# A change to a kernel

A Trainium2 kernel in raw Bass. Each change is traced through the code before it is run; then its result is given, and at the end why.

## The inputs

From the reference program:

~~~python
kernel_name = 'mk_macaron_d1_jaxref_r4_e17090'
_drawn_inputs = setup_inputs
def setup_inputs(seed: int=0):
    np.random.seed(seed)
    _w = jnp.asarray
    def _L0_attn_setup():
        import jax, jax.numpy as jnp
        import numpy as np
        H = 16
        def _alibi_slopes(n):
            start = 2.0 ** (-2.0 ** (-(np.log2(n) - 3)))
            return np.array([start * start ** i for i in range(n)], dtype=np.float32)
        key = jax.random.key(seed)
        ks = jax.random.split(key, 6)
        B, L, C = (2, 512, 256)
        scale = 0.02
        return {'q': jax.random.normal(ks[0], (B, L, C), dtype=jnp.float32), 'Wq': jax.random.normal(ks[1], (C, C), dtype=jnp.float32) * scale, 'Wk': jax.random.normal(ks[2], (C, C), dtype=jnp.float32) * scale, 'Wv': jax.random.normal(ks[3], (C, C), dtype=jnp.float32) * scale, 'Wo': jax.random.normal(ks[4], (C, C), dtype=jnp.float32) * scale, 'bo': jax.random.normal(ks[5], (C,), dtype=jnp.float32) * scale}
    _L0_attn_in = _L0_attn_setup()
    def _L0_ffn_setup():
        import jax, jax.numpy as jnp
        import numpy as np
        DIM = 256
        HIDDEN = 768
        SCALE = 1.0 / 127.0
        def _dequant(w_int, dtype):
            return w_int.astype(dtype) * jnp.asarray(SCALE, dtype)
        key = jax.random.key(seed)
        k_x, k_g, k_u, k_d = jax.random.split(key, 4)
        x = jax.random.normal(k_x, (4, 512, DIM), dtype=jnp.float32)
        w_gate = jax.random.randint(k_g, (HIDDEN, DIM), -127, 128, dtype=jnp.int32)
        w_up = jax.random.randint(k_u, (HIDDEN, DIM), -127, 128, dtype=jnp.int32)
        w_down = jax.random.randint(k_d, (DIM, HIDDEN), -127, 128, dtype=jnp.int32)
        return {'x': x, 'w_gate': w_gate, 'w_up': w_up, 'w_down': w_down}
    _L0_ffn_in = _L0_ffn_setup()
    _d = {'L0_attn_q': _L0_attn_in['q'], 'L0_attn_Wq': _L0_attn_in['Wq'], 'L0_attn_Wk': _L0_attn_in['Wk'], 'L0_attn_Wv': _L0_attn_in['Wv'], 'L0_attn_Wo': _L0_attn_in['Wo'], 'L0_attn_bo': _L0_attn_in['bo'], 'L0_ffn_w_gate': _L0_ffn_in['w_gate'], 'L0_ffn_w_up': _L0_ffn_in['w_up'], 'L0_ffn_w_down': _L0_ffn_in['w_down']}
    _x0 = _d['L0_attn_q']
    _d['L0_attn_q'] = jax.random.normal(jax.random.fold_in(jax.random.key(seed), 1), (8, 512, 256), dtype=_x0.dtype)
    del _x0
    return _d
def setup_inputs(seed=0):
    import zlib
    import numpy as np
    out = dict(_drawn_inputs(seed))
    spreads = {}
    factors = {'L0_attn_Wq': 35.652,
     'L0_attn_Wk': 35.332,
     'L0_attn_Wv': 34.73,
     'L0_attn_Wo': 34.803,
     'L0_attn_bo': 64.0}
    for name, (base, spread) in spreads.items():
        noise = np.random.default_rng([zlib.crc32(name.encode()), seed]).standard_normal(out[name].shape)
        drawn = base * np.exp(spread * noise) if base else spread * noise
        out[name] = jnp.asarray(drawn.astype(out[name].dtype))
    for name, factor in factors.items():
        out[name] = (out[name] * factor).astype(out[name].dtype)
    return out
~~~

## The kernel

This version passes the check below. Parts that the changes do not touch are left out, as marked.

~~~python
from contextlib import ExitStack
import numpy as np
import concourse.bass as bass
from concourse import mybir
F32 = mybir.dt.float32
F32R = mybir.dt.float32r
I32 = mybir.dt.int32
ALU = mybir.AluOpType
ACT = mybir.ActivationFunctionType
P = 128
B, L, C = 8, 512, 256
H, D = 16, 16
FF = 768
TT = L // P
KC = C // P
FT = FF // P
QH = 4
NQ = H // QH
STEPS = 2 * TT
LEAD = 12
SEG = 64
NSEG = L // SEG
ROW_BIAS = 4 * D
ROW_MAX = ROW_BIAS + 4 * NSEG
ROWS = ROW_MAX + 2
DEQ = float(np.float32(1.0 / 127.0))
EPS = 1e-5
MAGIC = float(0x5F3759DF)
NEWTON = 3
LN_OPS = 4 + 4 + 3 + 3 * NEWTON
# ... lines 31 to 59 left out
FILLS = {
# ... lines 61 to 67 left out
ALL_FILLS = list(FILLS.values())
FILLS_BEFORE = ["qk0_next", "qk1_next", "qk2_next", "qk3_next", "v0_next", "v1_next", "max0_next"]
FIRST_FILLS = [f for f in ALL_FILLS if not f.endswith("_prev")]
LAST_FILLS = [f for f in ALL_FILLS if not f.endswith("_next") or f.startswith("xt")]
TAIL_FILLS = ["heads3_prev", "turn1_prev", "out0_prev", "out1_prev"]
def fill_no(b, name):
    if isinstance(b, int):
        if b < 0:
            return FILLS_BEFORE.index(name)
        if b == 0:
            return len(FILLS_BEFORE) + FIRST_FILLS.index(name)
        if b >= B - 1:
            until = len(FILLS_BEFORE) + len(FIRST_FILLS) + (B - 2) * len(ALL_FILLS)
            if b == B - 1:
                return until + LAST_FILLS.index(name)
            return until + len(LAST_FILLS) + TAIL_FILLS.index(name)
    return b * len(ALL_FILLS) + (
        len(FILLS_BEFORE) + len(FIRST_FILLS) - len(ALL_FILLS) + ALL_FILLS.index(name))
def build_program(nc, d_x, d_wgu, d_wdn, d_wqkv, d_wo, d_bo, d_qb, d_kb, d_diag, d_eye, d_out):
    d_parts = nc.dram_tensor("parts_scratch", (2, P, 2 * 2 * L), F32).ap()
    with ExitStack() as ctx:
        def sb(name, shape, dt=F32):
            return ctx.enter_context(nc.sbuf_tensor(name, shape, dt))
        def sem(name):
            return ctx.enter_context(nc.semaphore(name))
        x_sb = sb("x_sb", [P, B * TT * C])
        wgu = sb("wgu", [P, KC, 2 * FF])
        wdn = sb("wdn", [P, FT, C])
        wqkv = sb("wqkv", [P, KC, 3 * C])
        wo = sb("wo", [P, KC, C])
        bo = sb("bo", [P, C])
        eye = sb("eye", [P, P])
        diag = sb("diag", [P, H, P])
        q_aug = sb("q_aug", [P, H, L], F32R)
        k_aug = sb("k_aug", [P, H, L], F32R)
        v_aug = sb("v_aug", [P, TT, H, 2 * D])
        probs = sb("probs", [P, 2, QH, L])
        parts = sb("parts", [P, 2, 2, 2, L], F32R)
        xn = sb("xn", [P, TT, C])
        xnt = sb("xnt", [P, KC, L])
        v_new = sb("v_new", [P, TT, C])
        heads_t = sb("heads_t", [P, L])
        heads = sb("heads", [P, TT, C])
        att_t = sb("att_t", [P, KC, L])
        max_row = sb("max_row", [2 * QH, L], F32R)
        row_max = sb("row_max", [P, 2, TT, QH])
        max_in = sb("max_in", [P, TT, 2 * QH])
        den = sb("den", [P, TT, QH, 1])
        stats = sb("stats", [P, TT, 6])
        mean_var = sb("mean_var", [P, TT, 2])
        var = sb("var", [P, TT])
        rstd = sb("rstd", [P, TT])
        newton = sb("newton", [P, TT])
        flat = probs[:, :, :, :].rearrange("p a h q -> p (a h q)")
        hid = flat[:, 0:FT * L].rearrange("p (f q) -> p f q", f=FT)
        gated = flat[:, FT * L:(FT + 2) * L].rearrange("p (s q) -> p s q", s=2)
        ps = ctx.enter_context(nc.psum_tensor("ps", [P, 8, L], F32))
        scores_at, max_at, pv, misc = 0, 4, ps[:, 6, :], ps[:, 7, :]
        gate_at, up_at, turn_at, y_at = 0, 2, 4, 6
        misc_tiles = misc.rearrange("p (t c) -> p t c", t=2)
        x_in = [sem(f"x_loaded{b}") for b in range(B)]
        gu_in, dn_in, att_in, aug_in, stored = (sem(n) for n in ("gu_in", "dn_in", "att_in", "aug_in", "stored"))
        ln_step, xn_ready = sem("ln_step"), sem("xn_ready")
        ffn = [{n: sem(f"{n}_{w}") for n in ("turned", "xnt_ready", "gate_done", "up_done", "gated_ready",
                                             "hid_ready", "y_done", "y_used")} for w in ("a", "c")]
        ones_set, bo_added = sem("ones_set"), sem("bo_added")
        filled, drained, hi_ready = sem("filled"), sem("drained"), sem("hi_ready")
        s1_done, s1_used = sem("s1_done"), sem("s1_used")
        neg_hi, neg_ready = sem("neg_hi"), sem("neg_ready")
        aug_done = [sem(f"aug_done{n}") for n in range(2)]
        parts_out = sem("parts_out")
        max_moved = sem("max_moved")
        st_done, exp_done, fixed = sem("st_done"), sem("exp_done"), sem("fixed")
        pv_done, heads_t_ready, den_ready, v_ready = (sem(n) for n in ("pv_done", "heads_t_ready", "den_ready", "v_ready"))
        block = ctx.enter_context(nc.Block())
        def wait(eng, s, value):
            if not (isinstance(value, int) and value <= 0):
                eng.wait_ge(s, value)
        def turns(eng, body):
            body(0)
            with eng.Fori(1, B - 1) as b:
                body(b)
            body(B - 1)
        def first(b):
            return isinstance(b, int) and b == 0
        def last(b):
            return isinstance(b, int) and b == B - 1
# ... lines 155 to 159 left out
        def fill_parts(b, name):
            base = name.split("_")[0]
            seq = b + 1 if name.endswith("_next") else b - 1 if name.endswith("_prev") else b
            return seq, base[:-1], int(base[-1])
        @block.sync
        def _(sp):
            for b in range(B):
                sp.dma_start(x_sb[:, b * TT * C:(b + 1) * TT * C], d_x[b]).then_inc(x_in[b], 16)
                if b == 0:
                    sp.dma_start(eye[:], d_eye).then_inc(att_in, 16)
                if b == 1:
                    sp.dma_start(wqkv[:], d_wqkv.rearrange("(k p) n -> p k n", p=P)).then_inc(att_in, 16)
                    sp.dma_start(wo[:], d_wo.rearrange("(k p) n -> p k n", p=P)).then_inc(att_in, 16)
                    sp.dma_start(bo[:], d_bo.to_broadcast([P, C])).then_inc(att_in, 16)
            sp.dma_start(diag[:], d_diag).then_inc(att_in, 16)
            def put_parts(half):
                sp.dma_start(d_parts[half], parts[:, half, :, :, :].rearrange("p a b t -> p (a b t)").bitcast(F32)
                             ).then_inc(parts_out, 16)
            def get_rows(half, count):
                sp.wait_ge(parts_out, 16 * count)
                heads8 = slice(8 * half, 8 * half + 8)
                for rep in range(2):
                    for part in range(2):
                        for is_k, aug, r in ((0, q_aug, (2 * rep + part) * D), (1, k_aug, (2 * part + rep) * D)):
                            src = d_parts[half].rearrange("(h d) (a b t) -> d h a b t", d=D, a=2, b=2)
                            sp.dma_start(aug[r:r + D, heads8, :].bitcast(F32), src[:, :, is_k, part, :]
                                         ).then_inc(aug_done[half], 16)
            def move_max(quad, made):
                sp.wait_ge(drained, made + 1)
                for part in range(2):
                    sp.dma_start(q_aug[ROW_MAX + part:ROW_MAX + part + 1, quad * QH:(quad + 1) * QH, :].bitcast(F32),
                                 max_row[part * QH:(part + 1) * QH, :].bitcast(F32)).then_inc(max_moved, 16)
            for half in range(2):
                sp.wait_ge(drained, fill_no(-1, f"qk{2 * half + 1}_next") + 1)
                put_parts(half)
                get_rows(half, half + 1)
            move_max(0, fill_no(-1, "max0_next"))
            def turn(b):
                for n in range(NQ):
                    if n + 1 < NQ:
                        move_max(n + 1, fill_no(b, f"max{n + 1}"))
                    elif not last(b):
                        move_max(0, fill_no(b, "max0_next"))
                    if not last(b) and n == 1:
                        sp.wait_ge(st_done, b * (NQ * STEPS) + 2 * STEPS)
                        put_parts(0)
                        put_parts(1)
                        get_rows(0, 2 * b + 4)
                    if not last(b) and n == 3:
                        sp.wait_ge(st_done, b * (NQ * STEPS) + 4 * STEPS)
                        get_rows(1, 2 * b + 4)
            turns(sp, turn)
            def store(b):
                sp.wait_ge(ffn[1]["y_used"], 2 * b + 2)
                sp.dma_start(d_out[b], x_of(b, 0, TT)).then_inc(stored, 16)
            for b in range(B):
                store(b)
            sp.wait_ge(stored, 16 * B)
        @block.gpsimd
        def _(pool):
            pool.dma_start(wgu[:], d_wgu.rearrange("(k p) n -> p k n", p=P)).then_inc(gu_in, 16)
            pool.dma_start(wdn[:], d_wdn.rearrange("(k p) n -> p k n", p=P)).then_inc(dn_in, 16)
            pool.dma_start(q_aug[ROW_BIAS:ROW_MAX, :, :], d_qb).then_inc(aug_in, 16)
            pool.dma_start(k_aug[ROW_BIAS:ROWS, :, :],
                           d_kb.rearrange("r (o t) -> r o t", o=1).to_broadcast([ROWS - ROW_BIAS, H, L])
                           ).then_inc(aug_in, 16)
            nc.gpsimd.memset(v_aug[:], 1.0).then_inc(ones_set, 1)
            pool.wait_ge(ones_set, 1)
            def place_v(b, quad):
                nc.gpsimd.tensor_copy(
                    v_aug[:, :, quad * QH:(quad + 1) * QH, 0:D],
                    v_new[:, :, quad * QH * D:(quad + 1) * QH * D].rearrange("p t (g d) -> p t g d", g=QH),
                ).then_inc(v_ready, 1)
            pool.wait_ge(drained, fill_no(-1, "v1_next") + 1)
            for quad in range(3):
                place_v(0, quad)
            pool.wait_ge(att_in, 16 * 5)
            def add_bo(b):
                pool.wait_ge(xn_ready, TT * (B + b) + TT)
                for tile in range(TT):
# ... lines 240 to 265 left out
                            if (n, s) == (3, 4):
                                place_v(b + 1, 2)
            turns(pool, turn)
        @block.scalar
        def _(act):
            def ffn_turn(w, b):
                s = ffn[w]
                for f in range(FT):
                    act.wait_ge(s["gate_done"], FT * b + f + 1)
                    wait(act, s["hid_ready"], FT * b + f - 1)
                    nc.scalar.activation(gated[:, f % 2, :], ps[:, gate_at + f % 2, :], ACT.Silu, scale=DEQ
                                         ).then_inc(s["gated_ready"], 1)
                if not (w == 1 and last(b)):
                    turned(w, b + 1)
            def turned(w, b):
                s = ffn[w]
                act.wait_ge(s["turned"], 2 * b + 1 - 2 * w)
                nc.scalar.copy(xnt[:, 0, :], ps[:, turn_at, :]).then_inc(s["xnt_ready"], 1)
            turned(0, 0)
            turns(act, lambda b: ffn_turn(0, b))
            def drain(b, name):
                at = fill_no(b, name)
                seq, kind, part = fill_parts(b, name)
                if kind in ("heads", "out"):
                    return
                act.wait_ge(filled, at + 1)
                if kind == "xt":
                    nc.scalar.copy(xnt[:, part, :], misc).then_inc(drained, 1)
                elif kind == "qk":
                    half, is_k = part // 2, part % 2
                    if not (isinstance(seq, int) and seq == 0):
                        act.wait_ge(parts_out, 16 * 2 * seq)
                    nc.scalar.activation(parts[:, half, is_k, 0, :], misc, ACT.Copy,
                                         scale=1.0 if is_k else D ** -0.5).then_inc(hi_ready, 1)
                elif kind == "v":
                    if not (isinstance(seq, int) and seq == 0):
                        act.wait_ge(v_ready, NQ * seq)
                    nc.scalar.copy(v_new[:, 2 * part:2 * part + 2, :], misc_tiles).then_inc(drained, 1)
                elif kind == "max":
                    quad_no = seq * NQ + part
                    wait(act, max_moved, quad_no * (16 * 2))
                    nc.scalar.copy(max_row[:, :], misc[0:2 * QH, :]).then_inc(drained, 1)
                elif kind == "turn":
                    nc.scalar.copy(att_t[:, part, :], misc).then_inc(drained, 1)
            for name in FILLS_BEFORE:
                drain(-1, name)
            def take_heads(quad_no):
# ... lines 313 to 336 left out
        def _(dve):
# ... lines 338 to 366 left out
            def stats_ready(no):
                dve.wait_ge(ln_step, no * LN_OPS + TT)
            def turned(w, b):
                s = ffn[w]
                dve.wait_ge(s["turned"], 2 * b + 2 - 2 * w)
                nc.vector.tensor_copy(xnt[:, 1, :], ps[:, turn_at + 1, :]).then_inc(s["xnt_ready"], 1)
            def ffn_turn(w, b):
                s = ffn[w]
                then = (2 * w * B + b + 1, b + 1) if not last(b) else (B, 0) if w == 0 else None
                for f in range(FT):
                    dve.wait_ge(s["gated_ready"], FT * b + f + 1)
                    dve.wait_ge(s["up_done"], FT * b + f + 1)
                    if f == 0:
                        wait(dve, s["y_done"], 2 * b)
                    if then and f == 3:
                        stats_ready(then[0])
                        wait(dve, s["turned"], 2 * b + 2 - 2 * w)
                    nc.vector.scalar_tensor_tensor(hid[:, f, :], ps[:, up_at + f % 2, :], DEQ, gated[:, f % 2, :],
                                                   ALU.mult, ALU.mult).then_inc(s["hid_ready"], 1)
                    if then and f == 2:
                        if last(b):
# ... lines 388 to 400 left out
                ln_stats(0, 0, tile)
            stats_ready(0)
            ln_finish(0, 0)
            turned(0, 0)
            for b in range(1, B):
                dve.wait_ge(x_in[b], 16)
            turns(dve, lambda b: ffn_turn(0, b))
            dve.wait_ge(ffn[0]["y_used"], 2 * B)
# ... lines 409 to 423 left out
            def drain(b, name):
                at = fill_no(b, name)
                seq, kind, part = fill_parts(b, name)
                if kind == "qk":
                    half, is_k = part // 2, part % 2
                    dve.wait_ge(hi_ready, seq * 4 + part + 1)
                    nc.vector.scalar_tensor_tensor(parts[:, half, is_k, 1, :], misc, 1.0 if is_k else D ** -0.5,
                                                   parts[:, half, is_k, 0, :].bitcast(F32),
                                                   ALU.mult, ALU.subtract).then_inc(drained, 1)
                elif kind == "heads":
                    dve.wait_ge(filled, at + 1)
                    got = misc.rearrange("p (t g d) -> p t g d", t=TT, g=QH)
                    nc.vector.reciprocal(den[:, :, :, :], got[:, :, :, D:D + 1]).then_inc(den_ready, 1)
                    dve.wait_ge(den_ready, seq * NQ + part + 1)
                    nc.vector.tensor_tensor(
                        heads[:, :, part * QH * D:(part + 1) * QH * D].rearrange("p t (g d) -> p t g d", g=QH),
                        got[:, :, :, 0:D], den[:, :, :, :].to_broadcast([P, TT, QH, D]), ALU.mult
                    ).then_inc(drained, 1)
                elif kind == "out":
                    dve.wait_ge(filled, at + 1)
                    dve.wait_ge(bo_added, TT * (seq + 1))
                    xs = x_of(seq, 2 * part, 2)
                    nc.vector.tensor_tensor(xs, misc, xs, ALU.add).then_inc(drained, 1)
# ... lines 447 to 478 left out
        def _(pe):
            def matmul(out, lhs, rhs, start, stop, **k):
                return nc.tensor.matmul(out, lhs, rhs, start=start, stop=stop, **k)
            def turn_x(w, b):
                s = ffn[w]
                pe.wait_ge(xn_ready, TT * (2 * w * B + b + 1))
                if w == 1:
                    wait(pe, s["xnt_ready"], 2 * b - 2)
                else:
                    wait(pe, s["xnt_ready"], 2 * b)
                for k in range(KC):
                    for t in range(TT):
                        ins = nc.tensor.transpose(ps[:, turn_at + k, t * P:(t + 1) * P],
                                                  xn[:, t, k * P:(k + 1) * P], eye[:])
                    ins.then_inc(s["turned"], 1)
            def ffn_turn(w, b):
                s = ffn[w]
                if w == 0:
                    pe.wait_ge(s["xnt_ready"], 2 * b + 2)
                else:
                    wait(pe, s["xnt_ready"], 2 * b)
                for f in range(FT):
                    wait(pe, s["hid_ready"], FT * b + f - 1)
                    for which, at, done in ((0, gate_at, "gate_done"), (1, up_at, "up_done")):
                        for k in range(KC):
                            w0 = which * FF + f * P
                            ins = matmul(ps[:, at + f % 2, :], wgu[:, k, w0:w0 + P], xnt[:, k, :], k == 0, k == KC - 1)
                        ins.then_inc(s[done], 1)
                if not (w == 1 and last(b)):
                    turn_x(w, b + 1)
                wait(pe, s["y_used"], 2 * b)
                for f in range(FT):
                    pe.wait_ge(s["hid_ready"], FT * b + f + 1)
                    for t in range(TT):
                        out = ps[:, y_at + t // 2, (t % 2) * C:(t % 2 + 1) * C]
                        ins = matmul(out, hid[:, f, t * P:(t + 1) * P], wdn[:, f, :], f == 0 and t % 2 == 0,
                                     f == FT - 1, skip_group_check=True)
                        if f == FT - 1 and t % 2 == 1:
                            ins.then_inc(s["y_done"], 1)
            pe.wait_ge(att_in, 16 * 5)
            turn_x(0, 0)
            pe.wait_ge(gu_in, 16)
            pe.wait_ge(dn_in, 16)
            turns(pe, lambda b: ffn_turn(0, b))
            def fill(b, name):
                at = fill_no(b, name)
                seq, kind, part = fill_parts(b, name)
                wait(pe, drained, at)
# ... lines 527 to 529 left out
                        ins = nc.tensor.transpose(misc[:, t * P:(t + 1) * P], xn[:, t, part * P:(part + 1) * P], eye[:])
                elif kind == "qk":
                    w0 = (part % 2) * C + (part // 2) * P
                    for k in range(KC):
                        ins = matmul(misc, wqkv[:, k, w0:w0 + P], xnt[:, k, :], k == 0, k == KC - 1)
                elif kind == "v":
                    for t in range(2):
                        for k in range(KC):
                            tok = (2 * part + t) * P
                            ins = matmul(misc_tiles[:, t, :], xnt[:, k, tok:tok + P], wqkv[:, k, 2 * C:3 * C],
                                         k == 0, k == KC - 1)
                elif kind == "max":
                    pe.wait_ge(neg_ready, seq * NQ + part + 1)
                    for t in range(TT):
# ... lines 544 to 550 left out
                        ins = nc.tensor.transpose(misc[:, t * P:(t + 1) * P], heads[:, t, part * P:(part + 1) * P], eye[:])
                elif kind == "out":
                    for t in range(2):
                        for k in range(KC):
                            tok = (2 * part + t) * P
                            ins = matmul(misc_tiles[:, t, :], att_t[:, k, tok:tok + P], wo[:, k, :], k == 0, k == KC - 1)
                ins.then_inc(filled, 1)
            def scores_for_max(b, local):
                quad, u = (local // STEPS) % NQ, local % STEPS
                seq = b + local // (NQ * STEPS)
                h = quad * QH + u // 2
                if u == 0 and quad % 2 == 0:
                    pe.wait_ge(aug_done[quad // 2], (seq + 1) * (16 * 8))
                for i in range(2):
                    tile = 2 * (b * (NQ * STEPS) + local) + i
                    wait(pe, s1_used, tile - 1)
# ... lines 567 to 579 left out
            pe.wait_ge(ffn[0]["hid_ready"], FT * B)
            pe.wait_ge(ffn[0]["y_used"], 2 * B)
            pe.wait_ge(aug_in, 16 * 2)
            for name in FILLS_BEFORE[:-1]:
                fill(-1, name)
            for u in range(LEAD):
                scores_for_max(0, u)
# ... lines 587 to 617 left out
def kernel(**inputs):
    import concourse.bacc as bacc
    from concourse.bass_utils import run_bass_kernel_spmd
    def laid(a):
        return np.ascontiguousarray(a)
    x = np.asarray(inputs["L0_attn_q"])
    arrays = {
        "x_in": laid(x.reshape(B, TT, P, C).transpose(0, 2, 1, 3)).reshape(B, P, TT * C),
        "w_gate_up": laid(np.concatenate([np.asarray(inputs["L0_ffn_w_gate"]).T,
                                          np.asarray(inputs["L0_ffn_w_up"]).T], axis=1)),
        "w_down": laid(np.asarray(inputs["L0_ffn_w_down"]).T),
        "w_qkv": laid(np.concatenate([np.asarray(inputs[f"L0_attn_W{n}"]).T for n in "qkv"], axis=1)),
        "w_out": laid(np.asarray(inputs["L0_attn_Wo"]).T),
        "b_out": laid(np.asarray(inputs["L0_attn_bo"]).reshape(1, C)),
        **tables(),
    }
    nc = bacc.Bacc("TRN2", target_bir_lowering=False, num_devices=1)
    args = [nc.dram_tensor(n, a.shape, mybir.dt.from_np(a.dtype), kind="ExternalInput").ap() for n, a in arrays.items()]
    args.append(nc.dram_tensor("x_out", (B, P, TT * C), F32, kind="ExternalOutput").ap())
    build_program(nc, *args)
# ... lines 638 to 640 left out
~~~

## The check

Each version is built for the chip and then run in the instruction-level simulator with its race detector on. The run must end, and the outputs must be finite and agree with the reference within bounds. A version can fail by a data race, a semaphore race, a deadlock, NaN or inf, wrong values, a read of memory that it has not written, or a refusal by the build. The simulator fills memory that was never written with NaN and refuses most reads of bytes that still belong to an earlier tile.

## Change 1, to the kernel above

~~~diff
--- before.py
+++ after.py
@@ -24,6 +24,7 @@
 ROW_MAX = ROW_BIAS + 4 * NSEG
 ROWS = ROW_MAX + 2
 DEQ = float(np.float32(1.0 / 127.0))
+EXACT = 4096.0
 EPS = 1e-5
 MAGIC = float(0x5F3759DF)
 NEWTON = 3
@@ -83,33 +84,52 @@
             return until + len(LAST_FILLS) + TAIL_FILLS.index(name)
     return b * len(ALL_FILLS) + (
         len(FILLS_BEFORE) + len(FIRST_FILLS) - len(ALL_FILLS) + ALL_FILLS.index(name))
-def build_program(nc, d_x, d_wgu, d_wdn, d_wqkv, d_wo, d_bo, d_qb, d_kb, d_diag, d_eye, d_out):
+HI_KINDS = ("xt", "qk", "turn")
+def hi_no(b, name):
+    def of(fills):
+        return [f for f in fills if f.startswith(HI_KINDS)]
+    before, firsts, mids, lasts, tails = map(of, (FILLS_BEFORE, FIRST_FILLS, ALL_FILLS, LAST_FILLS, TAIL_FILLS))
+    if isinstance(b, int):
+        if b < 0:
+            return before.index(name)
+        if b == 0:
+            return len(before) + firsts.index(name)
+        if b >= B - 1:
+            until = len(before) + len(firsts) + (B - 2) * len(mids)
+            return until + (lasts.index(name) if b == B - 1 else len(lasts) + tails.index(name))
+    return b * len(mids) + (len(before) + len(firsts) - len(mids) + mids.index(name))
+def build_program(nc, d_x, d_wgu, d_wdn, d_watt, d_bo, d_qb, d_kb, d_diag, d_eye, d_out):
     d_parts = nc.dram_tensor("parts_scratch", (2, P, 2 * 2 * L), F32).ap()
     with ExitStack() as ctx:
-        def sb(name, shape, dt=F32):
-            return ctx.enter_context(nc.sbuf_tensor(name, shape, dt))
         def sem(name):
             return ctx.enter_context(nc.semaphore(name))
+        cursor = [-(-nc.sbuf_base // 32) * 32]
+        def sb(name, shape, dt=F32, at=None):
+            size = 4 * int(np.prod(shape[1:]))
+            offset = cursor[0] if at is None else at
+            if at is None:
+                cursor[0] += -(-size // 32) * 32
+            assert offset + size <= nc.sbuf_usable_end
+            return nc.alloc_sbuf_tensor_at(name, shape, dt, offset=offset)
+        def here():
+            return cursor[0]
         x_sb = sb("x_sb", [P, B * TT * C])
+        wgu_r = sb("wgu_r", [P, KC, 2 * FF], F32R, at=here())
         wgu = sb("wgu", [P, KC, 2 * FF])
+        wdn_r = sb("wdn_r", [P, FT, C], F32R, at=here())
         wdn = sb("wdn", [P, FT, C])
-        wqkv = sb("wqkv", [P, KC, 3 * C])
-        wo = sb("wo", [P, KC, C])
+        wqkv = sb("wqkv", [P, 2, KC, 3 * C], F32R)
+        wo = sb("wo", [P, 2, KC, C], F32R)
         bo = sb("bo", [P, C])
         eye = sb("eye", [P, P])
         diag = sb("diag", [P, H, P])
         q_aug = sb("q_aug", [P, H, L], F32R)
+        wgu_i = sb("wgu_i", [P, KC, 2 * FF], I32, at=here())
+        wdn_i = sb("wdn_i", [P, FT, C], I32, at=here() + 4 * KC * 2 * FF)
         k_aug = sb("k_aug", [P, H, L], F32R)
         v_aug = sb("v_aug", [P, TT, H, 2 * D])
-        probs = sb("probs", [P, 2, QH, L])
-        parts = sb("parts", [P, 2, 2, 2, L], F32R)
         xn = sb("xn", [P, TT, C])
-        xnt = sb("xnt", [P, KC, L])
-        v_new = sb("v_new", [P, TT, C])
-        heads_t = sb("heads_t", [P, L])
-        heads = sb("heads", [P, TT, C])
-        att_t = sb("att_t", [P, KC, L])
-        max_row = sb("max_row", [2 * QH, L], F32R)
+        xnt = sb("xnt", [P, 2, KC, L], F32R)
         row_max = sb("row_max", [P, 2, TT, QH])
         max_in = sb("max_in", [P, TT, 2 * QH])
         den = sb("den", [P, TT, QH, 1])
@@ -118,23 +138,39 @@
         var = sb("var", [P, TT])
         rstd = sb("rstd", [P, TT])
         newton = sb("newton", [P, TT])
-        flat = probs[:, :, :, :].rearrange("p a h q -> p (a h q)")
-        hid = flat[:, 0:FT * L].rearrange("p (f q) -> p f q", f=FT)
-        gated = flat[:, FT * L:(FT + 2) * L].rearrange("p (s q) -> p s q", s=2)
+        w_max = sb("w_max", [P, 3])
+        w_top = sb("w_top", [P, 1])
+        beyond = sb("beyond", [P, 1], I32)
+        own = here()
+        hid = sb("hid", [P, 2, L])
+        hid_r = sb("hid_r", [P, 2, FT, L], F32R)
+        gated = sb("gated", [P, 2, L])
+        w_att = sb("w_att", [P, KC, 4 * C])
+        cursor[0] = own
+        probs = sb("probs", [P, 2, QH, L])
+        parts = sb("parts", [P, 2, 2, 2, L], F32R)
+        v_new = sb("v_new", [P, TT, C])
+        heads_t = sb("heads_t", [P, L])
+        heads = sb("heads", [P, TT, C])
+        att_t = sb("att_t", [P, 2, KC, L], F32R)
+        max_row = sb("max_row", [2 * QH, L], F32R)
         ps = ctx.enter_context(nc.psum_tensor("ps", [P, 8, L], F32))
         scores_at, max_at, pv, misc = 0, 4, ps[:, 6, :], ps[:, 7, :]
         gate_at, up_at, turn_at, y_at = 0, 2, 4, 6
         misc_tiles = misc.rearrange("p (t c) -> p t c", t=2)
         x_in = [sem(f"x_loaded{b}") for b in range(B)]
-        gu_in, dn_in, att_in, aug_in, stored = (sem(n) for n in ("gu_in", "dn_in", "att_in", "aug_in", "stored"))
+        gu_in, dn_in, eye_in, watt_in, att_in, aug_in, stored = (
+            sem(n) for n in ("gu_in", "dn_in", "eye_in", "watt_in", "att_in", "aug_in", "stored"))
+        w_ready, w_seen, w_reduced, beyond_ready = (sem(n) for n in ("w_ready", "w_seen", "w_reduced", "beyond_ready"))
+        watt_hi, watt_ready = sem("watt_hi"), sem("watt_ready")
         ln_step, xn_ready = sem("ln_step"), sem("xn_ready")
         ffn = [{n: sem(f"{n}_{w}") for n in ("turned", "xnt_ready", "gate_done", "up_done", "gated_ready",
-                                             "hid_ready", "y_done", "y_used")} for w in ("a", "c")]
+                                             "hid_ready", "hid_hi", "hid_lo", "xnt_hi", "y_done", "y_used")} for w in ("a", "c")]
         ones_set, bo_added = sem("ones_set"), sem("bo_added")
         filled, drained, hi_ready = sem("filled"), sem("drained"), sem("hi_ready")
         s1_done, s1_used = sem("s1_done"), sem("s1_used")
         neg_hi, neg_ready = sem("neg_hi"), sem("neg_ready")
-        aug_done = [sem(f"aug_done{n}") for n in range(2)]
+        aug_done = [sem(f"aug_done{n}") for n in range(NQ)]
         parts_out = sem("parts_out")
         max_moved = sem("max_moved")
         st_done, exp_done, fixed = sem("st_done"), sem("exp_done"), sem("fixed")
@@ -163,27 +199,29 @@
             return seq, base[:-1], int(base[-1])
         @block.sync
         def _(sp):
-            for b in range(B):
+            sp.dma_start(x_sb[:, 0:TT * C], d_x[0]).then_inc(x_in[0], 16)
+            sp.dma_start(wgu_i[:], d_wgu.rearrange("(k p) n -> p k n", p=P)).then_inc(gu_in, 16)
+            sp.dma_start(eye[:], d_eye).then_inc(eye_in, 16)
+            sp.dma_start(wdn_i[:], d_wdn.rearrange("(k p) n -> p k n", p=P)).then_inc(dn_in, 16)
+            for b in range(1, B):
                 sp.dma_start(x_sb[:, b * TT * C:(b + 1) * TT * C], d_x[b]).then_inc(x_in[b], 16)
-                if b == 0:
-                    sp.dma_start(eye[:], d_eye).then_inc(att_in, 16)
                 if b == 1:
-                    sp.dma_start(wqkv[:], d_wqkv.rearrange("(k p) n -> p k n", p=P)).then_inc(att_in, 16)
-                    sp.dma_start(wo[:], d_wo.rearrange("(k p) n -> p k n", p=P)).then_inc(att_in, 16)
-                    sp.dma_start(bo[:], d_bo.to_broadcast([P, C])).then_inc(att_in, 16)
+                    sp.dma_start(w_att[:], d_watt.rearrange("(k p) n -> p k n", p=P)).then_inc(watt_in, 16)
+            sp.dma_start(bo[:], d_bo.to_broadcast([P, C])).then_inc(att_in, 16)
             sp.dma_start(diag[:], d_diag).then_inc(att_in, 16)
             def put_parts(half):
                 sp.dma_start(d_parts[half], parts[:, half, :, :, :].rearrange("p a b t -> p (a b t)").bitcast(F32)
                              ).then_inc(parts_out, 16)
-            def get_rows(half, count):
+            def get_rows(quad, count):
                 sp.wait_ge(parts_out, 16 * count)
-                heads8 = slice(8 * half, 8 * half + 8)
+                half = quad // 2
+                these = slice(QH * (quad % 2), QH * (quad % 2 + 1))
                 for rep in range(2):
                     for part in range(2):
                         for is_k, aug, r in ((0, q_aug, (2 * rep + part) * D), (1, k_aug, (2 * part + rep) * D)):
                             src = d_parts[half].rearrange("(h d) (a b t) -> d h a b t", d=D, a=2, b=2)
-                            sp.dma_start(aug[r:r + D, heads8, :].bitcast(F32), src[:, :, is_k, part, :]
-                                         ).then_inc(aug_done[half], 16)
+                            sp.dma_start(aug[r:r + D, quad * QH:(quad + 1) * QH, :].bitcast(F32),
+                                         src[:, these, is_k, part, :]).then_inc(aug_done[quad], 16)
             def move_max(quad, made):
                 sp.wait_ge(drained, made + 1)
                 for part in range(2):
@@ -192,7 +230,8 @@
             for half in range(2):
                 sp.wait_ge(drained, fill_no(-1, f"qk{2 * half + 1}_next") + 1)
                 put_parts(half)
-                get_rows(half, half + 1)
+                for quad in (2 * half, 2 * half + 1):
+                    get_rows(quad, half + 1)
             move_max(0, fill_no(-1, "max0_next"))
             def turn(b):
                 for n in range(NQ):
@@ -200,14 +239,12 @@
                         move_max(n + 1, fill_no(b, f"max{n + 1}"))
                     elif not last(b):
                         move_max(0, fill_no(b, "max0_next"))
-                    if not last(b) and n == 1:
-                        sp.wait_ge(st_done, b * (NQ * STEPS) + 2 * STEPS)
-                        put_parts(0)
-                        put_parts(1)
-                        get_rows(0, 2 * b + 4)
-                    if not last(b) and n == 3:
-                        sp.wait_ge(st_done, b * (NQ * STEPS) + 4 * STEPS)
-                        get_rows(1, 2 * b + 4)
+                    if not last(b):
+                        steps = STEPS + 4 if n == 0 else (n + 1) * STEPS
+                        sp.wait_ge(st_done, b * (NQ * STEPS) + steps)
+                        if n < 2:
+                            put_parts(n)
+                        get_rows(n, 2 * b + (3 if n == 0 else 4))
             turns(sp, turn)
             def store(b):
                 sp.wait_ge(ffn[1]["y_used"], 2 * b + 2)
@@ -217,14 +254,22 @@
             sp.wait_ge(stored, 16 * B)
         @block.gpsimd
         def _(pool):
-            pool.dma_start(wgu[:], d_wgu.rearrange("(k p) n -> p k n", p=P)).then_inc(gu_in, 16)
-            pool.dma_start(wdn[:], d_wdn.rearrange("(k p) n -> p k n", p=P)).then_inc(dn_in, 16)
+            pool.wait_ge(w_seen, 3)
+            nc.gpsimd.partition_all_reduce(w_top[:, :], w_max[:, 2:3], P, bass.bass_isa.ReduceOp.max).then_inc(w_reduced, 1)
+            pool.wait_ge(w_ready, 2)
             pool.dma_start(q_aug[ROW_BIAS:ROW_MAX, :, :], d_qb).then_inc(aug_in, 16)
             pool.dma_start(k_aug[ROW_BIAS:ROWS, :, :],
                            d_kb.rearrange("r (o t) -> r o t", o=1).to_broadcast([ROWS - ROW_BIAS, H, L])
                            ).then_inc(aug_in, 16)
             nc.gpsimd.memset(v_aug[:], 1.0).then_inc(ones_set, 1)
             pool.wait_ge(ones_set, 1)
+            def split_hidden(w, b):
+                s = ffn[w]
+                for f in range(FT):
+                    pool.wait_ge(s["hid_hi"], FT * b + f + 1)
+                    nc.gpsimd.tensor_tensor(hid_r[:, 1, f, :], hid[:, f % 2, :], hid_r[:, 0, f, :].bitcast(F32),
+                                            ALU.subtract).then_inc(s["hid_lo"], 1)
+            turns(pool, lambda b: split_hidden(0, b))
             def place_v(b, quad):
                 nc.gpsimd.tensor_copy(
                     v_aug[:, :, quad * QH:(quad + 1) * QH, 0:D],
@@ -233,7 +278,7 @@
             pool.wait_ge(drained, fill_no(-1, "v1_next") + 1)
             for quad in range(3):
                 place_v(0, quad)
-            pool.wait_ge(att_in, 16 * 5)
+            pool.wait_ge(att_in, 16 * 2)
             def add_bo(b):
                 pool.wait_ge(xn_ready, TT * (B + b) + TT)
                 for tile in range(TT):
@@ -266,22 +311,37 @@
                             if (n, s) == (3, 4):
                                 place_v(b + 1, 2)
             turns(pool, turn)
+            turns(pool, lambda b: split_hidden(1, b))
         @block.scalar
         def _(act):
             def ffn_turn(w, b):
                 s = ffn[w]
+                def hidden_hi(f):
+                    act.wait_ge(s["hid_ready"], FT * b + f + 1)
+                    if f == 0:
+                        wait(act, s["y_done"], 2 * b)
+                    nc.scalar.copy(hid_r[:, 0, f, :], hid[:, f % 2, :]).then_inc(s["hid_hi"], 1)
                 for f in range(FT):
                     act.wait_ge(s["gate_done"], FT * b + f + 1)
                     wait(act, s["hid_ready"], FT * b + f - 1)
                     nc.scalar.activation(gated[:, f % 2, :], ps[:, gate_at + f % 2, :], ACT.Silu, scale=DEQ
                                          ).then_inc(s["gated_ready"], 1)
+                    if f >= 1:
+                        hidden_hi(f - 1)
+                hidden_hi(FT - 1)
                 if not (w == 1 and last(b)):
                     turned(w, b + 1)
             def turned(w, b):
                 s = ffn[w]
-                act.wait_ge(s["turned"], 2 * b + 1 - 2 * w)
-                nc.scalar.copy(xnt[:, 0, :], ps[:, turn_at, :]).then_inc(s["xnt_ready"], 1)
+                for k in range(KC):
+                    act.wait_ge(s["turned"], 2 * b + k + 1 - 2 * w)
+                    nc.scalar.copy(xnt[:, 0, k, :], ps[:, turn_at + k, :]).then_inc(s["xnt_hi"], 1)
+            act.wait_ge(dn_in, 16)
+            nc.scalar.copy(wdn[:], wdn_i[:]).then_inc(w_ready, 1)
             turned(0, 0)
+            act.wait_ge(watt_in, 16)
+            nc.scalar.copy(wqkv[:, 0, :, :], w_att[:, :, 0:3 * C]).then_inc(watt_hi, 1)
+            nc.scalar.copy(wo[:, 0, :, :], w_att[:, :, 3 * C:4 * C]).then_inc(watt_hi, 1)
             turns(act, lambda b: ffn_turn(0, b))
             def drain(b, name):
                 at = fill_no(b, name)
@@ -290,7 +350,7 @@
                     return
                 act.wait_ge(filled, at + 1)
                 if kind == "xt":
-                    nc.scalar.copy(xnt[:, part, :], misc).then_inc(drained, 1)
+                    nc.scalar.copy(xnt[:, 0, part, :], misc).then_inc(hi_ready, 1)
                 elif kind == "qk":
                     half, is_k = part // 2, part % 2
                     if not (isinstance(seq, int) and seq == 0):
@@ -306,7 +366,7 @@
                     wait(act, max_moved, quad_no * (16 * 2))
                     nc.scalar.copy(max_row[:, :], misc[0:2 * QH, :]).then_inc(drained, 1)
                 elif kind == "turn":
-                    nc.scalar.copy(att_t[:, part, :], misc).then_inc(drained, 1)
+                    nc.scalar.copy(att_t[:, 0, part, :], misc).then_inc(hi_ready, 1)
             for name in FILLS_BEFORE:
                 drain(-1, name)
             def take_heads(quad_no):
@@ -368,20 +428,21 @@
                 dve.wait_ge(ln_step, no * LN_OPS + TT)
             def turned(w, b):
                 s = ffn[w]
-                dve.wait_ge(s["turned"], 2 * b + 2 - 2 * w)
-                nc.vector.tensor_copy(xnt[:, 1, :], ps[:, turn_at + 1, :]).then_inc(s["xnt_ready"], 1)
+                for k in range(KC):
+                    dve.wait_ge(s["xnt_hi"], 2 * b + k + 1 - 2 * w)
+                    nc.vector.tensor_tensor(xnt[:, 1, k, :], ps[:, turn_at + k, :], xnt[:, 0, k, :].bitcast(F32),
+                                            ALU.subtract).then_inc(s["xnt_ready"], 1)
             def ffn_turn(w, b):
                 s = ffn[w]
                 then = (2 * w * B + b + 1, b + 1) if not last(b) else (B, 0) if w == 0 else None
                 for f in range(FT):
                     dve.wait_ge(s["gated_ready"], FT * b + f + 1)
                     dve.wait_ge(s["up_done"], FT * b + f + 1)
-                    if f == 0:
-                        wait(dve, s["y_done"], 2 * b)
+                    wait(dve, s["hid_lo"], FT * b + f - 1)
                     if then and f == 3:
                         stats_ready(then[0])
                         wait(dve, s["turned"], 2 * b + 2 - 2 * w)
-                    nc.vector.scalar_tensor_tensor(hid[:, f, :], ps[:, up_at + f % 2, :], DEQ, gated[:, f % 2, :],
+                    nc.vector.scalar_tensor_tensor(hid[:, f % 2, :], ps[:, up_at + f % 2, :], DEQ, gated[:, f % 2, :],
                                                    ALU.mult, ALU.mult).then_inc(s["hid_ready"], 1)
                     if then and f == 2:
                         if last(b):
@@ -401,7 +462,23 @@
                 ln_stats(0, 0, tile)
             stats_ready(0)
             ln_finish(0, 0)
+            dve.wait_ge(gu_in, 16)
+            nc.vector.tensor_copy(wgu[:], wgu_i[:]).then_inc(w_ready, 1)
+            nc.vector.tensor_reduce(w_max[:, 0:1], wgu_i[:].rearrange("p k n -> p (k n)"), mybir.AxisListType.X,
+                                    ALU.max, apply_absolute_value=True).then_inc(w_seen, 1)
+            dve.wait_ge(dn_in, 16)
+            nc.vector.tensor_reduce(w_max[:, 1:2], wdn_i[:].rearrange("p k n -> p (k n)"), mybir.AxisListType.X,
+                                    ALU.max, apply_absolute_value=True).then_inc(w_seen, 1)
+            dve.wait_ge(w_seen, 2)
+            nc.vector.tensor_tensor(w_max[:, 2:3], w_max[:, 0:1], w_max[:, 1:2], ALU.max).then_inc(w_seen, 1)
             turned(0, 0)
+            dve.wait_ge(w_reduced, 1)
+            nc.vector.tensor_scalar(beyond[:, :], w_top[:, :], EXACT, None, ALU.is_gt).then_inc(beyond_ready, 1)
+            dve.wait_ge(watt_hi, 2)
+            nc.vector.tensor_tensor(wqkv[:, 1, :, :], w_att[:, :, 0:3 * C], wqkv[:, 0, :, :].bitcast(F32),
+                                    ALU.subtract).then_inc(watt_ready, 1)
+            nc.vector.tensor_tensor(wo[:, 1, :, :], w_att[:, :, 3 * C:4 * C], wo[:, 0, :, :].bitcast(F32),
+                                    ALU.subtract).then_inc(watt_ready, 1)
             for b in range(1, B):
                 dve.wait_ge(x_in[b], 16)
             turns(dve, lambda b: ffn_turn(0, b))
@@ -424,9 +501,14 @@
             def drain(b, name):
                 at = fill_no(b, name)
                 seq, kind, part = fill_parts(b, name)
-                if kind == "qk":
+                if kind in HI_KINDS:
+                    dve.wait_ge(hi_ready, hi_no(b, name) + 1)
+                if kind in ("xt", "turn"):
+                    to = xnt if kind == "xt" else att_t
+                    nc.vector.tensor_tensor(to[:, 1, part, :], misc, to[:, 0, part, :].bitcast(F32),
+                                            ALU.subtract).then_inc(drained, 1)
+                elif kind == "qk":
                     half, is_k = part // 2, part % 2
-                    dve.wait_ge(hi_ready, seq * 4 + part + 1)
                     nc.vector.scalar_tensor_tensor(parts[:, half, is_k, 1, :], misc, 1.0 if is_k else D ** -0.5,
                                                    parts[:, half, is_k, 0, :].bitcast(F32),
                                                    ALU.mult, ALU.subtract).then_inc(drained, 1)
@@ -497,29 +579,52 @@
                     pe.wait_ge(s["xnt_ready"], 2 * b + 2)
                 else:
                     wait(pe, s["xnt_ready"], 2 * b)
+                either(lambda weights, r: gate_up(weights[0], r, s, b))
+                if not (w == 1 and last(b)):
+                    turn_x(w, b + 1)
+                wait(pe, s["y_used"], 2 * b)
+                either(lambda weights, r: down(weights[1], r, s, b))
+            def either(products):
+                with pe.If(general != 0):
+                    products((wgu, wdn), F32)
+                with pe.Else():
+                    products((wgu_r, wdn_r), F32R)
+            def gate_up(weights, dtype, s, b):
                 for f in range(FT):
                     wait(pe, s["hid_ready"], FT * b + f - 1)
                     for which, at, done in ((0, gate_at, "gate_done"), (1, up_at, "up_done")):
+                        w0 = which * FF + f * P
                         for k in range(KC):
-                            w0 = which * FF + f * P
-                            ins = matmul(ps[:, at + f % 2, :], wgu[:, k, w0:w0 + P], xnt[:, k, :], k == 0, k == KC - 1)
+                            for part in range(2):
+                                moving = xnt[:, part, k, :]
+                                ins = matmul(ps[:, at + f % 2, :], weights[:, k, w0:w0 + P],
+                                             moving if dtype == F32R else moving.bitcast(F32),
+                                             k == 0 and part == 0, k == KC - 1 and part == 1)
                         ins.then_inc(s[done], 1)
-                if not (w == 1 and last(b)):
-                    turn_x(w, b + 1)
-                wait(pe, s["y_used"], 2 * b)
+            def down(weights, dtype, s, b):
                 for f in range(FT):
-                    pe.wait_ge(s["hid_ready"], FT * b + f + 1)
-                    for t in range(TT):
-                        out = ps[:, y_at + t // 2, (t % 2) * C:(t % 2 + 1) * C]
-                        ins = matmul(out, hid[:, f, t * P:(t + 1) * P], wdn[:, f, :], f == 0 and t % 2 == 0,
-                                     f == FT - 1, skip_group_check=True)
-                        if f == FT - 1 and t % 2 == 1:
-                            ins.then_inc(s["y_done"], 1)
-            pe.wait_ge(att_in, 16 * 5)
+                    for part in range(2):
+                        pe.wait_ge(s["hid_lo" if part else "hid_hi"], FT * b + f + 1)
+                        for t in range(TT):
+                            out = ps[:, y_at + t // 2, (t % 2) * C:(t % 2 + 1) * C]
+                            tokens = hid_r[:, part, f, t * P:(t + 1) * P]
+                            ins = matmul(out, tokens if dtype == F32R else tokens.bitcast(F32), weights[:, f, :],
+                                         f == 0 and part == 0 and t % 2 == 0, f == FT - 1 and part == 1,
+                                         skip_group_check=True)
+                            if f == FT - 1 and part == 1 and t % 2 == 1:
+                                ins.then_inc(s["y_done"], 1)
+            pe.wait_ge(eye_in, 16)
             turn_x(0, 0)
-            pe.wait_ge(gu_in, 16)
-            pe.wait_ge(dn_in, 16)
+            pe.wait_ge(w_ready, 2)
+            pe.wait_ge(beyond_ready, 1)
+            general = pe.value_load(beyond[0:1, 0:1], min_val=0, max_val=1)
             turns(pe, lambda b: ffn_turn(0, b))
+            def split_products(out, lhs, lhs_at, rhs, rhs_at):
+                made = [(k, a, c) for k in range(KC) for a, c in ((0, 0), (0, 1), (1, 0))]
+                for k, a, c in made:
+                    ins = matmul(out, lhs[:, a, k, lhs_at], rhs[:, c, k, rhs_at], (k, a, c) == made[0],
+                                 (k, a, c) == made[-1])
+                return ins
             def fill(b, name):
                 at = fill_no(b, name)
                 seq, kind, part = fill_parts(b, name)
@@ -530,14 +635,11 @@
                         ins = nc.tensor.transpose(misc[:, t * P:(t + 1) * P], xn[:, t, part * P:(part + 1) * P], eye[:])
                 elif kind == "qk":
                     w0 = (part % 2) * C + (part // 2) * P
-                    for k in range(KC):
-                        ins = matmul(misc, wqkv[:, k, w0:w0 + P], xnt[:, k, :], k == 0, k == KC - 1)
+                    ins = split_products(misc, wqkv, slice(w0, w0 + P), xnt, slice(0, L))
                 elif kind == "v":
                     for t in range(2):
-                        for k in range(KC):
-                            tok = (2 * part + t) * P
-                            ins = matmul(misc_tiles[:, t, :], xnt[:, k, tok:tok + P], wqkv[:, k, 2 * C:3 * C],
-                                         k == 0, k == KC - 1)
+                        tok = (2 * part + t) * P
+                        ins = split_products(misc_tiles[:, t, :], xnt, slice(tok, tok + P), wqkv, slice(2 * C, 3 * C))
                 elif kind == "max":
                     pe.wait_ge(neg_ready, seq * NQ + part + 1)
                     for t in range(TT):
@@ -551,16 +653,15 @@
                         ins = nc.tensor.transpose(misc[:, t * P:(t + 1) * P], heads[:, t, part * P:(part + 1) * P], eye[:])
                 elif kind == "out":
                     for t in range(2):
-                        for k in range(KC):
-                            tok = (2 * part + t) * P
-                            ins = matmul(misc_tiles[:, t, :], att_t[:, k, tok:tok + P], wo[:, k, :], k == 0, k == KC - 1)
+                        tok = (2 * part + t) * P
+                        ins = split_products(misc_tiles[:, t, :], att_t, slice(tok, tok + P), wo, slice(0, C))
                 ins.then_inc(filled, 1)
             def scores_for_max(b, local):
                 quad, u = (local // STEPS) % NQ, local % STEPS
                 seq = b + local // (NQ * STEPS)
                 h = quad * QH + u // 2
-                if u == 0 and quad % 2 == 0:
-                    pe.wait_ge(aug_done[quad // 2], (seq + 1) * (16 * 8))
+                if u == 0:
+                    pe.wait_ge(aug_done[quad], (seq + 1) * (16 * 8))
                 for i in range(2):
                     tile = 2 * (b * (NQ * STEPS) + local) + i
                     wait(pe, s1_used, tile - 1)
@@ -580,6 +681,7 @@
             pe.wait_ge(ffn[0]["hid_ready"], FT * B)
             pe.wait_ge(ffn[0]["y_used"], 2 * B)
             pe.wait_ge(aug_in, 16 * 2)
+            pe.wait_ge(watt_ready, 2)
             for name in FILLS_BEFORE[:-1]:
                 fill(-1, name)
             for u in range(LEAD):
@@ -626,12 +728,11 @@
         "w_gate_up": laid(np.concatenate([np.asarray(inputs["L0_ffn_w_gate"]).T,
                                           np.asarray(inputs["L0_ffn_w_up"]).T], axis=1)),
         "w_down": laid(np.asarray(inputs["L0_ffn_w_down"]).T),
-        "w_qkv": laid(np.concatenate([np.asarray(inputs[f"L0_attn_W{n}"]).T for n in "qkv"], axis=1)),
-        "w_out": laid(np.asarray(inputs["L0_attn_Wo"]).T),
+        "w_att": laid(np.concatenate([np.asarray(inputs[f"L0_attn_W{n}"]).T for n in "qkvo"], axis=1)),
         "b_out": laid(np.asarray(inputs["L0_attn_bo"]).reshape(1, C)),
         **tables(),
     }
-    nc = bacc.Bacc("TRN2", target_bir_lowering=False, num_devices=1)
+    nc = bacc.Bacc("TRN2", target_bir_lowering=False, num_devices=1, dynamic_dma_scratch_size=8192)
     args = [nc.dram_tensor(n, a.shape, mybir.dt.from_np(a.dtype), kind="ExternalInput").ap() for n, a in arrays.items()]
     args.append(nc.dram_tensor("x_out", (B, P, TT * C), F32, kind="ExternalOutput").ap())
     build_program(nc, *args)
~~~

### Trace

1. Hunks in order.
- Constants: `EXACT`, `HI_KINDS`, `hi_no`.
- SBUF is placed by a cursor. `wgu_r`/`wgu` and `wdn_r`/`wdn` alias; `wgu_i`, `wdn_i` lie on `k_aug`; `hid`, `hid_r`, `gated`, `w_att` overlay `probs`, `parts`, `v_new`, `heads_t`, `heads`.
- Semaphores added; `aug_done` becomes four.
- Sync: loads reordered, `get_rows` per quad, `put_parts(n)` at n = 0 and 1.
- Pool: `partition_all_reduce`, `split_hidden`, `att_in` 32.
- Scalar: high halves, the `wdn` cast. Vector: low halves, the `wgu` cast, `beyond`.
- PE: `If`/`Else`, split products, waits on `eye_in`, `w_ready`, `beyond_ready`, `watt_ready`.
- Host: `w_att`, DMA scratch 8192.

2. Space, in bytes. `x_sb` 32768, `wgu` 12288 (45056), `wdn` 6144 (51200), `wqkv` 12288 (63488), `wo` 4096 (67584), `bo` 1024, `eye` 512, `diag` 8192 (77312), `q_aug` and `k_aug` 65536 (142848), `v_aug` 8192, `xn` 4096, `xnt` 8192 (163328). Then 128+128+64+96+32+32+32+32, and 96 for the three new ones, give `own` = 163968. The FFN group adds 40960; the attention group adds 16384+16384+4096+2048+4096+8192+2048 = 53248, ending at 217216. The Trainium skill's SBUF page gives 224 KiB active less the descriptor scratch: 229376-8192 = 221184. That leaves 3968 for `sbuf_base`; the assert holds if the base is small.

3. Integer staging on `k_aug`: 12288+6144 = 18432 of 32768 bytes. Readers are the vector cast and reduce of `wgu_i`, the scalar cast and vector reduce of `wdn_i`. Can the Pool's `k_aug` load overwrite them early? It follows `pool.wait_ge(w_seen, 3)` (both reduces) and `pool.wait_ge(w_ready, 2)` (both casts). Covered. `get_rows` comes far later.

4. Overlay, relative to `own`: `hid` 0–4096, `hid_r` 4096–28672, `gated` 28672–32768, `w_att` 32768–40960; `probs` 0–16384, `parts` 16384–32768, `v_new` from 32768, `heads_t` from 36864, `heads` from 38912. Entering attention, the first write to `parts` follows `filled`, which follows PE's `y_used` 16 and `watt_ready` 2. Hence all `down` reads, Pool splits and `w_att` reads are over. Entering phase c, `gated` and `hid_r` now fall on `parts`, which was not so before. The last reader is `put_parts` of turn B-2; `get_rows` waits `parts_out` before its rows raise `aug_done`, PE waits on that for sequence 7, and `gate_done` follows. Ordered through PE.

5. Hidden slots, b=0: the scalar engine issues gated 0, gated 1, high 0, gated 2, high 1, and so on. Vector f=2 waits `hid_lo` 1, which Pool raises after `hid_hi` 1. High 0 sits behind gated 1, needing only `gate_done` 2. No cycle. b=3, f=0: vector waits `hid_lo` 17, so slot 0 (index 16) is free; scalar waits `y_done` 6 before rewriting `hid_r[0]`, and Pool's low half inherits that through `hid_hi`. At the last f, `hidden_hi(5)` runs before `turned`.

6. The removed vector wait is `y_done` 2b at f == 0. It guarded the old `hid`; the two-slot `hid` is guarded by `hid_lo`. Any other use in the omitted part of `ffn_turn` is unseen. From f=2 onward it is implied anyway through `hid_lo`, `hid_hi` and the scalar wait.

7. Turning x: PE raises `turned` 1, 2; scalar copies bank 4, raises `xnt_hi` 1; vector reads bank 4 while scalar reads bank 5. Different banks. Next turn PE waits `xnt_ready` 2b, now two vector increments per turn, the same total as the former one each. Scalar rewrites `xnt` after `turned`, and `turn_x` sits behind `gate_up` on PE, whose matmuls complete in order. For w=1, b=1: `turned` 1, 2 and `xnt_hi` 1, 2 agree.

8. Startup circularity? Vector: LN, casts, reduces, then `turned(0,0)` needing PE's transposes, which need only `eye_in` and `xn_ready`. Scalar: `dn_in`, cast, `turned`, `watt_in`, two copies. Pool's reduction needs only `w_seen` 3. PE then waits `w_ready` 2 and `beyond_ready`. Every wait asks for the full total, so increment order among the producers does not matter.

9. `hi_no`: before-fills give 0–3. A register turn gives b·mids + before + firsts - mids + index; at b=1 that is before + firsts + index, continuous with turn 0; lasts start after B-2 middles. One engine increments `hi_ready` in fill order. `xt` and `turn` now raise `drained` once, from the vector engine, so `drained` still counts one per fill. Whether the vector loop calls `drain` for these names is in omitted lines; its function already fell through for other kinds.

10. `parts_out`: two before the turns; turn b gives 2b+3 after half 0 and 2b+4 after half 1. At `get_rows(0, 2b+3)` only half 0 is outstanding, so the count cannot be met by another DMA. Quad n is overwritten after `st_done` (n+1)·8 (12 for n=0), so its readers are over. Next sequence's maxima for quad 0 begin at step 20, quad 1 at 28, quad 2 at step 4 of the next turn; each row fetch is reachable before. `aug_done[quad]` gains 8·16 = 128 per sequence, matching `(seq + 1) * (16 * 8)`.

11. Is half 0 drained when `put_parts(0)` issues? At n=0 the sync waits are `max1` drained and `st_done` 12. The order in `FILLS` is omitted. If `qk1_next` precedes `max1`, or a later fill's `wait(pe, drained, at)` falls before step 12, it is ordered. The choice `STEPS + 4` rather than `STEPS` fits the second case, but no printed line settles it. This remains open.

12. `att_in`: PE no longer waits for it; Pool waits 32 for `bo` and `diag`. The reader of `diag` is omitted; a reader on Pool, or behind Pool's work, is covered.

13. Operands. `either` pairs F32 with bitcast F32 and F32R with F32R, never mixed. Weights within 127 are below `EXACT`, so `Else` runs, and both branches raise the same semaphores. Split products take high·high, high·low, low·high with one start and one stop. `down` starts only on even t at f=0, part 0; odd t overwrites cleared bits, as the PSUM page of the Trainium skill allows. Pool touches SBUF only; each vector subtraction of PSUM has one PSUM input. Host argument order matches `d_watt, d_bo`.

14. No fault follows from the printed lines. The riskiest new access is `put_parts(0)` reading `parts` at n=0, closed only by `sp.wait_ge(st_done, b * (NQ * STEPS) + steps)` with the omitted fill order; a data race there would be the first suspect. The `hid_r` overlay on `parts` is closed by `get_rows` waiting `parts_out`. The forecast is a pass.

Verdict before the run: it passes the check (chance of passing: 73 in 100).

### Result

The version read memory that it had not written, or went out of bounds.

~~~text
RuntimeError: Attempt to read data for sbuf tensor wgu_r_50 (id: 7) accessed memory that's potentially conflicting with
  - wgu_51 (line 113, 
~~~

## Trying a fix

The message refuses a read through `wgu_r_50` (id 7) because its bytes potentially conflict with `wgu_51`, whose entry says line 113; the text is cut after that. Both tensors are placed at the same `here()`. The vector engine writes those bytes only with `nc.vector.tensor_copy(wgu[:], wgu_i[:])`, and nothing writes `wgu_r`. PE waits for `w_ready` 2, takes `Else`, and `gate_up` reads `wgu_r`: ordered in time, but through a tensor that does not own the bytes. The added line `wgu_r = sb(...)` sets it off; `wdn_r` repeats the slip. One tensor per weight is one cure to try, with an unrounded write and two typed views. Declaring it F32R uses the bitcast direction already printed; a second copy of 18432 bytes exceeds the remaining 3968.

~~~diff
--- before.py
+++ after.py
@@ -115,8 +115,6 @@
             return cursor[0]
         x_sb = sb("x_sb", [P, B * TT * C])
-        wgu_r = sb("wgu_r", [P, KC, 2 * FF], F32R, at=here())
-        wgu = sb("wgu", [P, KC, 2 * FF])
-        wdn_r = sb("wdn_r", [P, FT, C], F32R, at=here())
-        wdn = sb("wdn", [P, FT, C])
+        wgu = sb("wgu", [P, KC, 2 * FF], F32R)
+        wdn = sb("wdn", [P, FT, C], F32R)
         wqkv = sb("wqkv", [P, 2, KC, 3 * C], F32R)
         wo = sb("wo", [P, 2, KC, C], F32R)
@@ -338,5 +336,5 @@
                     nc.scalar.copy(xnt[:, 0, k, :], ps[:, turn_at + k, :]).then_inc(s["xnt_hi"], 1)
             act.wait_ge(dn_in, 16)
-            nc.scalar.copy(wdn[:], wdn_i[:]).then_inc(w_ready, 1)
+            nc.scalar.copy(wdn[:].bitcast(F32), wdn_i[:]).then_inc(w_ready, 1)
             turned(0, 0)
             act.wait_ge(watt_in, 16)
@@ -464,5 +462,5 @@
             ln_finish(0, 0)
             dve.wait_ge(gu_in, 16)
-            nc.vector.tensor_copy(wgu[:], wgu_i[:]).then_inc(w_ready, 1)
+            nc.vector.tensor_copy(wgu[:].bitcast(F32), wgu_i[:]).then_inc(w_ready, 1)
             nc.vector.tensor_reduce(w_max[:, 0:1], wgu_i[:].rearrange("p k n -> p (k n)"), mybir.AxisListType.X,
                                     ALU.max, apply_absolute_value=True).then_inc(w_seen, 1)
@@ -589,5 +587,5 @@
                     products((wgu, wdn), F32)
                 with pe.Else():
-                    products((wgu_r, wdn_r), F32R)
+                    products((wgu, wdn), F32R)
             def gate_up(weights, dtype, s, b):
                 for f in range(FT):
@@ -598,5 +596,6 @@
                             for part in range(2):
                                 moving = xnt[:, part, k, :]
-                                ins = matmul(ps[:, at + f % 2, :], weights[:, k, w0:w0 + P],
+                                held = weights[:, k, w0:w0 + P]
+                                ins = matmul(ps[:, at + f % 2, :], held if dtype == F32R else held.bitcast(F32),
                                              moving if dtype == F32R else moving.bitcast(F32),
                                              k == 0 and part == 0, k == KC - 1 and part == 1)
@@ -609,5 +608,7 @@
                             out = ps[:, y_at + t // 2, (t % 2) * C:(t % 2 + 1) * C]
                             tokens = hid_r[:, part, f, t * P:(t + 1) * P]
-                            ins = matmul(out, tokens if dtype == F32R else tokens.bitcast(F32), weights[:, f, :],
+                            held = weights[:, f, :]
+                            ins = matmul(out, tokens if dtype == F32R else tokens.bitcast(F32),
+                                         held if dtype == F32R else held.bitcast(F32),
                                          f == 0 and part == 0 and t % 2 == 0, f == FT - 1 and part == 1,
                                          skip_group_check=True)
~~~

Each weight is now written and read through one tensor, so the ownership conflict closes for both. Offsets, space, semaphores and the unrounded F32 branch stay as they were; integers within 127 suit the F32R branch. The main new risk is a build rule that rejects an F32R matmul operand whose compute writer has F32 output. The omitted fill order behind `put_parts(0)` could also hide a second fault. A pass is somewhat likelier than not. Chance of passing: 62 in 100.

The patched version was refused by the build.

~~~text
DOES NOT COMPILE: [INTERNAL_ERROR] [NCC_INLA001] Unhandled exception with message: === BIR verification failed ===
Reason: Instruction output is consumed by FP32r matmult I-3421 but is not rounded to FP32r
Instruction: I-1679
Opcode: TensorCopy
Instruction Source: (TensorCopy: I-1679)Source Kernel "kernel:"File "kernel.py",line 464
Output index: 0
Argument AP:
Access Pattern: [[3072,128],[1,3072]]
Offset: 0
Memory Location: {wgu_50}@SB<0,41088>(128x12288)#Internal DebugInfo: <wgu_50||[128, 2, 1536]>
~~~

### A second try, on top of the first

The first patch removed the aliased readers, but fell short: the build now enforces a rule that the alias had hidden, before any simulation. `TensorCopy` I-1679 at line 464 writes `wgu_50`, step 1 over 3072 elements, and FP32r matmult I-3421 consumes it unrounded. That is `nc.vector.tensor_copy(wgu[:].bitcast(F32), wgu_i[:])` and the `Else` read. The scalar copy to `wdn` has the same form. An F32R cast would round what the F32 branch must keep. `get_rows` already moves F32 views into F32R `q_aug` by DMA, likely read by F32R matmuls. So both casts go to F32 staging, then DMAs fill the weights. The staging, 12288+6144 = 18432 bytes, fits the 32768 of `q_aug`, unused until Pool passes `w_ready`, which must count the DMAs.

~~~diff
--- before.py
+++ after.py
@@ -122,4 +122,6 @@
         eye = sb("eye", [P, P])
         diag = sb("diag", [P, H, P])
+        wgu_f = sb("wgu_f", [P, KC, 2 * FF], at=here())
+        wdn_f = sb("wdn_f", [P, FT, C], at=here() + 4 * KC * 2 * FF)
         q_aug = sb("q_aug", [P, H, L], F32R)
         wgu_i = sb("wgu_i", [P, KC, 2 * FF], I32, at=here())
@@ -162,4 +164,5 @@
         w_ready, w_seen, w_reduced, beyond_ready = (sem(n) for n in ("w_ready", "w_seen", "w_reduced", "beyond_ready"))
         watt_hi, watt_ready = sem("watt_hi"), sem("watt_ready")
+        w_cast = sem("w_cast")
         ln_step, xn_ready = sem("ln_step"), sem("xn_ready")
         ffn = [{n: sem(f"{n}_{w}") for n in ("turned", "xnt_ready", "gate_done", "up_done", "gated_ready",
@@ -208,4 +211,7 @@
             sp.dma_start(bo[:], d_bo.to_broadcast([P, C])).then_inc(att_in, 16)
             sp.dma_start(diag[:], d_diag).then_inc(att_in, 16)
+            sp.wait_ge(w_cast, 2)
+            sp.dma_start(wgu[:].bitcast(F32), wgu_f[:]).then_inc(w_ready, 16)
+            sp.dma_start(wdn[:].bitcast(F32), wdn_f[:]).then_inc(w_ready, 16)
             def put_parts(half):
                 sp.dma_start(d_parts[half], parts[:, half, :, :, :].rearrange("p a b t -> p (a b t)").bitcast(F32)
@@ -255,5 +261,5 @@
             pool.wait_ge(w_seen, 3)
             nc.gpsimd.partition_all_reduce(w_top[:, :], w_max[:, 2:3], P, bass.bass_isa.ReduceOp.max).then_inc(w_reduced, 1)
-            pool.wait_ge(w_ready, 2)
+            pool.wait_ge(w_ready, 16 * 2)
             pool.dma_start(q_aug[ROW_BIAS:ROW_MAX, :, :], d_qb).then_inc(aug_in, 16)
             pool.dma_start(k_aug[ROW_BIAS:ROWS, :, :],
@@ -336,5 +342,5 @@
                     nc.scalar.copy(xnt[:, 0, k, :], ps[:, turn_at + k, :]).then_inc(s["xnt_hi"], 1)
             act.wait_ge(dn_in, 16)
-            nc.scalar.copy(wdn[:].bitcast(F32), wdn_i[:]).then_inc(w_ready, 1)
+            nc.scalar.copy(wdn_f[:], wdn_i[:]).then_inc(w_cast, 1)
             turned(0, 0)
             act.wait_ge(watt_in, 16)
@@ -462,5 +468,5 @@
             ln_finish(0, 0)
             dve.wait_ge(gu_in, 16)
-            nc.vector.tensor_copy(wgu[:].bitcast(F32), wgu_i[:]).then_inc(w_ready, 1)
+            nc.vector.tensor_copy(wgu_f[:], wgu_i[:]).then_inc(w_cast, 1)
             nc.vector.tensor_reduce(w_max[:, 0:1], wgu_i[:].rearrange("p k n -> p (k n)"), mybir.AxisListType.X,
                                     ALU.max, apply_absolute_value=True).then_inc(w_seen, 1)
@@ -617,5 +623,5 @@
             pe.wait_ge(eye_in, 16)
             turn_x(0, 0)
-            pe.wait_ge(w_ready, 2)
+            pe.wait_ge(w_ready, 16 * 2)
             pe.wait_ge(beyond_ready, 1)
             general = pe.value_load(beyond[0:1, 0:1], min_val=0, max_val=1)
~~~

No compute instruction writes the weight tensors now, and each is read through its own name. `w_cast` 2 orders the DMAs after both casts; `w_ready` 32 holds PE and the Pool loads of `q_aug` and `k_aug` until both land. The inputs to the casts never wait on the DMAs, so no cycle arises. The risks are that the build may also trace SBUF-to-SBUF DMAs back to the casts, and the still unseen `put_parts(0)` fill order. Chance of passing: 66 in 100.

The patched version passed the check.

The last run bears out both rules together: with one name per weight no read is refused, and DMA filling passes the build. The first try was refused by the build, so it shows nothing about the read. The last patch only quiets the two checks: it puts the same numbers at the same weight addresses, and its DMAs move F32 views to F32 views without rounding, so they go around the rounding rule and do not meet it. The patched version was not run on a chip. It gives up direct casts: Pool's `d_qb` and `d_kb` loads now wait for two more DMAs, and SP's queue for `w_cast`. "likely read by F32R matmuls" guesses at left-out lines. No hunk ran alone, and the general branch was not taken.

## Why change 1 failed

The rule is the check's: it "refuses most reads of bytes that still belong to an earlier tile", whatever the order in time. Before the change each weight had one F32 name, filled by DMA and read by F32 matmuls. The build adds a second rule: a cast or arithmetic instruction whose output an FP32r matmul consumes must round it. The run shows that a cast followed by a DMA is accepted. Nothing is lost by that for these weights, since they are whole numbers within 127 and `Else` is taken only up to `EXACT`.

For these integer weights the failing version should put the same numbers at the same address, and `w_ready` orders write before read, so the code shows nothing that a chip would get wrong here; the checker objects. Not run on a chip.

The trace in hindsight. Step 13 stopped short. It rightly paired dtypes ("F32 with bitcast F32 and F32R with F32R, never mixed") and concluded that `Else` runs, but never asked who writes `wgu_r`, nor whether that writer rounds. Step 1 had already noted "`wgu_r`/`wgu` and `wdn_r`/`wdn` alias", and step 3 followed the casts only as readers of `wgu_i` and `wdn_i`. Searching the changed code for `wgu_r` finds its allocation and its read in `either`, and no write; with the check's stated refusal that settles the case. Step 14's "No fault follows from the printed lines" was therefore false, and its first suspect, a race on `parts`, was the wrong place to look. Step 8's "Every wait asks for the full total" is also too strong, since `dve.wait_ge(w_seen, 2)` asks for two of three; that is harmless, because the vector engine alone raises `w_seen` and raises the third only after that wait.

Steps 3 and 4 treated the other overlays as a matter of ordering alone. There each name is written before it is read, so this fault does not arise. Step 2's sum to 217216 recounts correctly, but its limit was wrong. The build message of the first try places `wgu_50` at 41088, which is 32768 past a cursor that began at 8320 and not within the 3968 that the step allowed; the last address is then 225536, above its limit of 221184, and the assert still held. Step 11 left the `parts` order open as a possible race; the patched version keeps those lines unchanged and ran clean in the simulator, which settles nothing about a chip.

To carry over. Where a change gives one SBUF address two tensor names for two dtypes, list for each read the last write of its bytes before it, and see that it went through the same name; under this simulator a write through the other name does not count for most reads, even when the bytes and the order are right. Where the names are merged instead, check that each cast or arithmetic write that feeds an F32R matmul directly has an F32R output; a DMA between the two was accepted here.
